# A change to a kernel

A Trainium2 kernel in raw Bass. Each change is traced through the code before it is run; then its result is given, and at the end why.

## The inputs

From the reference program:

~~~python
kernel_name = 'mk_decoder_postln_d1_seqx_r4_8f1ff5'
~~~

The reference program's inputs, by name, type and shape:

~~~text
x: float32 [32, 256, 256]
ctx_1024: float32 [32, 256, 256]
mask_BxS2_bk1: bool [32, 256]
L0_attn_ln1_w: float32 [4, 256]
L0_attn_conv_w: float32 [4, 256, 4]
L0_attn_conv_b: float32 [4, 256]
L0_attn_wi: float32 [4, 4, 64, 64]
L0_attn_wf: float32 [4, 4, 64, 64]
L0_attn_wz: float32 [4, 4, 64, 64]
L0_attn_wo: float32 [4, 4, 64, 64]
L0_attn_rker: float32 [4, 4, 64, 4, 64]
L0_attn_cell_b: float32 [4, 4, 4, 64]
L0_attn_gn_w: float32 [4, 256]
L0_attn_ln2_w: float32 [4, 256]
L0_attn_ff_up: float32 [4, 256, 672]
L0_attn_ff_down: float32 [4, 336, 256]
L0_attn_post_w: float32 [256]
L0_xattn_Wq: float32 [256, 1024]
L0_xattn_Wkv: float32 [256, 2048]
L0_xattn_Wo: float32 [1024, 256]
L0_xattn_bo: float32 [256]
L0_ffn_w_gate: float32 [1024, 256]
L0_ffn_w_up: float32 [1024, 256]
L0_ffn_w_down: float32 [256, 1024]
~~~

## The kernel

This version passes the check below. Parts that the changes do not touch are left out, as marked.

~~~python
from contextlib import ExitStack
import concourse.bass as bass
from concourse import mybir
F32 = mybir.dt.float32
F16 = mybir.dt.float16
BF16 = mybir.dt.bfloat16
U8 = mybir.dt.uint8
U32 = mybir.dt.uint32
ACT = mybir.ActivationFunctionType
ALU = mybir.AluOpType
AX_X = mybir.AxisListType.X
P = 128
B, S, D = 32, 256, 256
LAYERS, DH, TAPS, UP = 4, 64, 4, 336
HEADS = D // DH
HALF = D // P
# ... lines 17 to 30 stand in the diff
INNER = AHEADS * ADH
APAIRS = AHEADS // 2
FF = 1024
KT = S // P
CLIP = 5.0
SCALE = ADH ** -0.5
ROUND = 1.5 * 2.0 ** 23
ENGINES, DMA = 4, 16
LOG_EXP = "natural_log_exp_and_others"
SLOTS = 2
QT = S // P
SHARED = 8
def carried(nc, ctx, a):
    def sb(name, shape, dt=F32):
        return ctx.enter_context(nc.sbuf_tensor(name, shape, dt))
    k = {"gate": sb("gate", [P, QT, FF]), "hidden": sb("hidden_f32", [P, QT, FF]), "scores": sb("scores", [P, SHARED, 2 * S]),
         "sums": sb("exps_of_both_halves", [P, SHARED, S]), "x": sb("x_tokens", [P, SLOTS, QT, D]),
         "context": sb("context_features", [P, SLOTS, HALF, S]), "ff": sb("ff_raw", [P, 3, HALF * FF]),
         "post": sb("post_scale", [P, D]), "bo": sb("bo", [P, D]), "mask": sb("mask_words", [P, KT * B // 4], U32),
         "loaded": ctx.enter_context(nc.semaphore("weights2_loaded")),
         "batch_loaded": [ctx.enter_context(nc.semaphore(f"batch_loaded{i}")) for i in range(SLOTS)]}
    def flat(t):
        return t.rearrange("p a n -> p (a n)")
    pieces = [(k["mask"][:], a["mask"]), (k["post"][:], a["post"].broadcast_to([P, D])), (k["bo"][:], a["bo"].broadcast_to([P, D]))]
    for n in range(HALF):
        for c in range(0, INNER, 512):
            at = n * INNER + c
            pieces.append((flat(k["gate"][:])[:, at:at + 512], a["wq"][:, n, c:c + 512]))
            pieces.append((flat(k["hidden"][:])[:, at:at + 512], a["wkv"][:, n, c:c + 512]))
            pieces.append((flat(k["scores"][:])[:, at:at + 512], a["wkv"][:, n, INNER + c:INNER + c + 512]))
# ... lines 61 to 66 left out
    for i in range(SLOTS):
        k["pieces"].append((k["x"][:, i], a["x"][0:S, i:i + 1, :].rearrange("(q p) o d -> p q (o d)", p=P), k["batch_loaded"][i]))
        k["pieces"].append((k["context"][:, i], a["ctx"][:, :, i], k["batch_loaded"][i]))
    return k
def build(nc, a, out):
    x4 = nc.dram_tensor("x4_scratch", [STEPS, B, D], F32, kind="Internal").ap()
# ... lines 73 to 78 left out
def slstm(nc, ctx, a, x4, pieces):
    def sb(name, shape, dt=F32):
        return ctx.enter_context(nc.sbuf_tensor(name, shape, dt))
    def sem(name):
        return ctx.enter_context(nc.semaphore(name))
    bank = ctx.enter_context(nc.psum_tensor("banks", [P, 8, 512], F32))
    UPG, UPV, FD, CV = 4, 5, 6, 7
    wg = sb("gate_weights", [P, LAYERS, HALF, GATES, DH])
    rk = sb("recurrent_weights", [P, LAYERS, HALF, GATES, DH])
    up = sb("up_centred", [P, LAYERS, HALF, 2 * UP])
    down = sb("down", [UT, LAYERS, UTILES, D])
    conv_w = sb("conv_taps", [P, LAYERS, HALF, TAPS])
    conv_b = sb("conv_bias", [P, LAYERS, HALF])
    taps = sb("conv_taps_by_token", [P, TAPS, HALF, LAYERS, B])
    prod = sb("conv_products", [P, TAPS, HALF * P])
    part = sb("conv_partial_sums", [P, 2, TAPS + 1, HALF * P])
# ... lines 95 to 114 stand in the diff
    xo = sb("layer_outputs", [P, ORING, D])
    gnc = sb("centre_and_scale", [P, LAYERS, HALF, DH])
    centre = sb("centre_of_head", [P, DH])
    h = sb("h", [P, D])
    half_r = sb("half_cell_ratio", [P, D])
    ls = sb("log_normaliser", [P, D])
    v = sb("log_normaliser_minus_i", [P, D])
    fb = sb("softplus_logs", [P, D])
    sf = sb("softplus_of_minus_f", [P, D])
# ... lines 124 to 134 stand in the diff
    gl, hid = sb("gelu_of_gate", [P, UP]), sb("hidden", [P, UP])
    ht = sb("h_features", [P, HALF, P])
    xst = sb("convolved_features", [P, HALF, P])
    xnt = sb("normed_features", [P, NRING, HALF, P])
    xmt = sb("after_cell_features", [P, HALF, P])
    hidt = sb("hidden_features1", [UT, UTILES, P])
    w_loaded, w_step, up_means, w_ready = sem("weights_loaded"), sem("weights_step"), sem("up_means"), sem("weights_ready")
    made, const_made, zeroed = sem("constants_begun"), sem("constants_made"), sem("state_zeroed")
# ... lines 143 to 171 stand in the diff
        return ap.rearrange("p (h d) -> p h d", h=HEADS)
    def group(l):
        return slice(32 * l, 32 * l + 32)
    LOADS = 10
    FIRST_PIECE = 40
    with nc.Block() as block:
        @block.sync
        def _(sy):
            for dst, src in ((wg, a["gate_w"]), (rk, a["rker"]), (up, a["ff_up"]), (down, a["ff_down"]), (conv_w, a["conv_w"]), (conv_b, a["conv_b"]),
# ... lines 181 to 203 stand in the diff
                    sy.dma_start(dst, src).then_inc(done, DMA)
            sy.wait_ge(x_loaded, STEPS * DMA)
            sy.wait_ge(x_moved, STEPS * DMA)
            sy.wait_ge(x_stored, STEPS * DMA)
        @block.tensor
        def _(pe):
            def transposes(b, at, src, done):
                for n in range(HALF):
                    mm = nc.tensor.transpose(bank[:, b, at + n * P:at + (n + 1) * P], src[:, n * P:(n + 1) * P], ident[:])
                mm.then_inc(done, 1)
            def by_head(j, w, src, g0, g1):
                for n in range(HALF):
                    for l in range(LAYERS):
                        for odd in range(2):
                            r = slice(DH * odd, DH * odd + DH)
                            at = n * GATES * DH
                            mm = nc.tensor.matmul(bank[group(l), 2 * (j % 2) + odd, at + g0 * DH:at + g1 * DH], src[r, n, group(l)],
# ... lines 221 to 234 stand in the diff
                            r = slice(DH * odd, DH * odd + DH)
# ... lines 236 to 270 stand in the diff
                    for n in range(HALF):
                        mm = nc.tensor.matmul(bank[:, 2 * l + m, 0:UP], mean_w[:], up[:, l, n, m * UP:(m + 1) * UP], start=n == 0,
                                              stop=n == HALF - 1)
            mm.then_inc(up_means, 1)
# ... lines 275 to 367 stand in the diff
            dve.sem_inc(zeroed, 1)
            dve.wait_ge(w_loaded, DMA * LOADS)
            for l in range(LAYERS):
                for m in range(HALF):
                    nc.vector.tensor_scalar(up[:, l, m, :], up[:, l, m, :], ln2[:, l, m:m + 1], None, ALU.mult).then_inc(w_step, 1)
                    n += 1
            assert n == UP_SCALED, n
            dve.wait_ge(const_made, 4)
            for l in range(LAYERS):
                for m in range(HALF):
                    w_ = wg[:, l, m, 2:4, :].rearrange("p g d -> p (g d)")
                    nc.vector.tensor_scalar(w_, w_, ln1[:, l, m:m + 1], None, ALU.mult).then_inc(w_step, 1)
            nc.vector.scalar_tensor_tensor(out=conv_w[:], in0=conv_w[:], scalar=0.5, in1=ln1[:][:, :, :, None].broadcast_to(
                [P, LAYERS, HALF, TAPS]), op0=ALU.mult, op1=ALU.mult).then_inc(w_step, 1)
            for w_ in (wg, rk):
                f_ = w_[:].rearrange("p l h g d -> p (l h) g d")[:, :, 1, :]
                nc.vector.tensor_scalar(f_, f_, -1.0, None, ALU.mult).then_inc(w_step, 1)
            for r in (0, 64):
                nc.vector.tensor_scalar(centre[r:r + DH, :], ident[r:r + DH, r:r + DH], -1.0 / DH, None, ALU.add).then_inc(w_step, 1)
            n += LAYERS * HALF + 5
            dve.wait_ge(w_step, n)
            nc.vector.tensor_tensor(gnc[:].rearrange("p l n d -> p (l n) d"), gnc[:].rearrange("p l n d -> p (l n) d"),
                                    centre[:, None, :].broadcast_to([P, LAYERS * HALF, DH]), ALU.mult).then_inc(w_step, 1)
            n += 1
            for k in range(TAPS):
                w_ = conv_w[:, :, :, TAPS - 1 - k].rearrange("p l n -> p n l")
                nc.vector.tensor_copy(taps[:, k], w_[:, :, :, None].broadcast_to([P, HALF, LAYERS, B])).then_inc(w_step, 1)
            for turn_ in range(2):
                for k in range(TAPS + 1):
                    b_ = conv_b[:].rearrange("p l n -> p n l")
                    nc.vector.tensor_scalar(part[:, turn_, k].rearrange("p (n l b) -> p n l b", n=HALF, l=LAYERS),
                                            b_[:, :, :, None].broadcast_to([P, HALF, LAYERS, B]), 0.5, None, ALU.mult).then_inc(w_step, 1)
            n += TAPS + 2 * (TAPS + 1)
            f_ = rows[:, 0:1024].rearrange("p (h g d) -> p h g d", h=HEADS, g=GATES)[:, :, 1, :]
            nc.vector.tensor_scalar(f_, f_, -1.0, None, ALU.mult).then_inc(bias_made, 1)
            nc.vector.tensor_reduce(part_of[:], which[:].rearrange("p g k -> p k g"), AX_X, ALU.add).then_inc(bias_made, 1)
# ... lines 404 to 406 left out
            nc.vector.scalar_tensor_tensor(out=rows_rest[:], in0=rows[:], scalar=ROW_SCALE, in1=rows_hi[:], op0=ALU.mult,
                                           op1=ALU.subtract).then_inc(bias_made, 1)
# ... lines 409 to 411 left out
            nc.vector.tensor_tensor(rows_lo[:], rows_rest[:], rows_mid[:], ALU.subtract).then_inc(bias_made, 1)
            nc.vector.tensor_scalar(bias[0:3 * LAYERS], rows_hi[:], part_of[:, 0:1], None, ALU.mult).then_inc(bias_made, 1)
            dve.wait_ge(bias_made, 7)
            nc.vector.scalar_tensor_tensor(out=bias[0:3 * LAYERS], in0=rows_mid[:], scalar=part_of[:, 1:2], in1=bias[0:3 * LAYERS], op0=ALU.mult,
                                           op1=ALU.add).then_inc(bias_made, 1)
            dve.wait_ge(bias_made, 8)
            nc.vector.scalar_tensor_tensor(out=bias[0:3 * LAYERS], in0=rows_lo[:], scalar=part_of[:, 2:3], in1=bias[0:3 * LAYERS], op0=ALU.mult,
                                           op1=ALU.add).then_inc(bias_made, 1)
            nc.vector.tensor_scalar(pick16[0:3 * LAYERS], pick[:], 1.0 / ROW_SCALE, None, ALU.mult).then_inc(bias_made, 1)
            dve.wait_ge(up_means, 1)
            for l in range(LAYERS):
                for m in range(HALF):
                    w_ = up[:, l, m, :].rearrange("p (k n) -> p k n", k=2)
                    nc.vector.tensor_tensor(w_, w_, bank[:, 2 * l:2 * l + 2, 0:UP], ALU.subtract).then_inc(w_step, 1)
                    n += 1
            dve.wait_ge(w_step, n)
            for b in (UPG, UPV):
                nc.vector.memset(bank[:, b, :], 0.0).then_inc(w_step, 1)
                n += 1
            dve.wait_ge(w_step, n)
# ... lines 432 to 512 stand in the diff
            nc.gpsimd.memset(onesr[:], 1.0).then_inc(made, 1)
            pool.wait_ge(made, 2)
            nc.gpsimd.affine_select(out=ident[:], in_=ones[:], compare_op=ALU.is_equal, fill=0.0, base=0,
                                    pattern=[[1, P]], channel_multiplier=-1).then_inc(const_made, 1)
            nc.gpsimd.affine_select(out=which[:], in_=onesr[:, 0:3 * LAYERS].rearrange("p (g k) -> p g k", k=3), compare_op=ALU.is_equal, fill=0.0,
                                    base=0, pattern=[[3, LAYERS], [1, 3]], channel_multiplier=-1).then_inc(const_made, 1)
            nc.gpsimd.affine_select(out=pick[:].rearrange("p (g b) -> p g b", b=B), in_=onesr[:].rearrange("p (g b) -> p g b", b=B),
                                    compare_op=ALU.is_ge, fill=0.0, base=0, pattern=[[-3, LAYERS], [0, B]],
                                    channel_multiplier=1).then_inc(const_made, 1)
            pool.wait_ge(const_made, 3)
            nc.gpsimd.affine_select(out=pick[:].rearrange("p (g b) -> p g b", b=B), in_=pick[:].rearrange("p (g b) -> p g b", b=B),
# ... lines 524 to 547 stand in the diff
    def sem(name):
        return ctx.enter_context(nc.semaphore(name))
    SLOTS = 2
    QT = S // P
    RING, QUADS = 8, AHEADS // 4
    SCORES, UBANKS, OUTB, FFB = 3, 5, 5, 6
    AV, DEN = SCORES, SCORES + 1
# ... lines 555 to 558 left out
    bank = ctx.enter_context(nc.psum_tensor("banks2", [P, 8, 512], F32))
    w_hi = sb("qkv_weights_hi", [P, 3, HALF, INNER], F16)
    w_lo = sb("qkv_weights_lo", [P, 3, HALF, INNER], F16)
    wo_hi, wo_lo = sb("wo_hi", [P, APAIRS, D], F16), sb("wo_lo", [P, APAIRS, D], F16)
    gate, hf, pr, psum, xt, cb, ff_raw, post, bo, mask_words = [kept[n] for n in (
        "gate", "hidden", "scores", "sums", "x", "context", "ff", "post", "bo", "mask")]
# ... lines 565 to 574 left out
    eps = sb("eps2", [P, 1])
# ... lines 576 to 580 left out
    xc_hi = sb("batch_inputs_hi", [P, SLOTS, 2, HALF, S], F16)
    xc_lo = sb("batch_inputs_lo", [P, SLOTS, 2, HALF, S], F16)
# ... lines 583 to 587 left out
    ot = sb("attended", [P, 2, 2, S])
# ... lines 589 to 591 left out
    stat = sb("bn_stats", [P, QT, 6])
    mv = sb("mean_var", [P, QT, 2])
    lrstd, rstd = sb("log_rstd2", [P, QT]), sb("rstd2", [P, QT])
# ... lines 595 to 604 left out
    hqt = sb("hidden_features", [P, QT, FF // P, P], BF16)
# ... lines 606 to 617 left out
    unit_ready, hi_done, lo_done, v_done = sem("unit_ready"), sem("unit_hi_done"), sem("unit_lo_done"), sem("v_done")
# ... lines 619 to 622 left out
    rstd_step, x2_done, quant_step = sem("rstd_step"), sem("x2_done"), sem("quant_step")
    xqt_ready, xqt_done = sem("xqt_ready"), sem("xqt_done")
    gu_ready, gate_done, h_done, hquant_step = sem("gu_ready"), sem("gate_done"), sem("h_done"), sem("hquant_step")
    hqt_ready, hqt_done = sem("hqt_ready"), sem("hqt_done")
    down_ready, z_done, zmv_done, zrstd_step, res_done = (sem("down_ready"), sem("z_done"), sem("zmv_done"),
# ... lines 628 to 649 left out
    with nc.Block() as block:
# ... lines 651 to 729 left out
        def _(pe):
            def unit(j, u):
# ... lines 732 to 749 left out
                src = 0 if m == 0 else 1
                parts = ((w_hi, xc_hi), (w_lo, xc_hi), (w_hi, xc_lo))
                if m < 2:
                    for i in range(2):
                        for part, (w_, x_) in enumerate(parts):
                            for h in range(HALF):
                                mm = nc.tensor.matmul(bank[:, b, i * S:(i + 1) * S],
                                                      w_[:, m, h, (2 * n + i) * P:(2 * n + i + 1) * P], x_[:, j % SLOTS, src, h, :],
                                                      start=part == 0 and h == 0, stop=part == 2 and h == HALF - 1)
                else:
                    kt, c = n // 2, n % 2
                    for part, (w_, x_) in enumerate(parts):
                        for h in range(HALF):
                            mm = nc.tensor.matmul(bank[:, b, :], x_[:, j % SLOTS, src, h, kt * P:(kt + 1) * P],
# ... lines 764 to 766 left out
            def scores(j, pair):
# ... lines 768 to 771 left out
                for kt in range(KT):
                    for part, (k_, q_) in enumerate(((k_hi, q_hi), (k_lo, q_hi), (k_hi, q_lo))):
                        for hh in range(2):
                            r = slice(ADH * hh, ADH * (hh + 1))
                            mm = nc.tensor.matmul(bank[:, (2 * pair + hh) % SCORES, kt * S:(kt + 1) * S],
# ... lines 777 to 1371 left out
~~~

## The check

Each version is built for the chip and then run in the instruction-level simulator with its race detector on. The run must end, and the outputs must be finite and agree with the reference within bounds. A version can fail by a data race, a semaphore race, a deadlock, NaN or inf, wrong values, a read of memory that it has not written, or a refusal by the build. The simulator fills memory that was never written with NaN and refuses most reads of bytes that still belong to an earlier tile.

## Change 1, to the kernel above

~~~diff
--- before.py
+++ after.py
@@ -17,14 +17,16 @@
 GATES = 4
 UT = 112
 UTILES = UP // UT
-LAG = 7
-LEAD = 4
-STEPS = 284
-FIRST = LEAD + 3 * LAG + 3
+LAG = 6
+LN1_BEHIND, OUT_BEHIND = 4, 3
+LEAD = LAG - LN1_BEHIND
+FIRST = LEAD + 3 * LAG + OUT_BEHIND
+STEPS = S + FIRST
+STARTED = LEAD + 3 * LAG + 1
 XROWS = STEPS + 2
-XRING, NRING, MRING, ORING = 7, 4, 4, 4
+XRING, NRING, MRING, ORING = 6, 4, 4, 4
 ROW_SCALE = 16.0
-UP_SCALED = 34
+UP_SCALED = 39
 EPS = 1e-5
 NEVER = -1e30
 AHEADS, ADH = 16, 64
@@ -95,20 +97,20 @@
     ln1 = sb("ln1_scale", [P, LAYERS, HALF])
     ln2 = sb("ln2_scale", [P, LAYERS, HALF])
     BIAS = 2 * 512
+    H_SCALE = DH ** -0.5
     rows = sb("bias_rows", [3 * LAYERS, BIAS])
     rows_rest = sb("bias_rows_rest", [3 * LAYERS, BIAS])
     rows_hi, rows_mid, rows_lo = (sb("bias_hi", [3 * LAYERS, BIAS], F16), sb("bias_mid", [3 * LAYERS, BIAS], F16),
                                   sb("bias_lo", [3 * LAYERS, BIAS], F16))
-    bias = sb("bias_parts", [64, BIAS], F16)
+    bias = sb("bias_parts", [P, BIAS], F16)
     which = sb("which_part_of", [3 * LAYERS, LAYERS, 3])
     part_of = sb("which_part", [3 * LAYERS, 3])
     ones = sb("ones", [P, P])
     onesr = sb("ones_rows", [3 * LAYERS, P])
     pick = sb("layer_of_row", [3 * LAYERS, P])
-    pick16 = sb("layer_of_row16", [64, P], F16)
+    pick16 = sb("layer_of_row16", [P, P], F16)
     ident = sb("identity", [P, P])
     mean_w = sb("mean_over_features", [P, P])
-    eps = sb("eps", [P, 1])
     begun = sb("quarter_when_begun", [P, STEPS])
     never = sb("never_when_not_begun", [P, STEPS])
     xr = sb("layer_inputs", [P, XRING, D])
@@ -124,11 +126,14 @@
     dl = sb("minus_decay_logit", [P, D])
     spb = sb("growth_logs", [P, D])
     sp = sb("growth", [P, D])
-    zt, td, ot = sb("tanh_z", [P, D]), sb("tanh_half_d", [P, D]), sb("tanh_half_o", [P, D])
-    stat = sb("bn_stats1", [P, HEADS, 6])
+    td = sb("tanh_half_d", [P, D])
     stat2, stat1 = sb("bn_stats_ln2", [P, 6]), sb("bn_stats_ln1", [P, 6])
-    mv = sb("mean_var1", [P, HEADS + 2, 2])
-    lrs, rs = sb("log_rstd", [P, HEADS + 2]), sb("rstd", [P, HEADS + 2])
+    moments = sb("moments", [P, 18])
+    head_stat, mv2, mv1 = moments[:, 0:12].rearrange("p (n k) -> p n k", k=6), moments[:, 13:15], moments[:, 16:18]
+    variances = moments[:].rearrange("p (i k) -> p i k", k=3)[:, :, 2]
+    lrs, rstd = sb("log_rstd", [P, HEADS + 2]), sb("rstd", [P, HEADS + 2])
+    rs, rs2, rs1 = rstd[:, 0:HEADS], rstd[:, HEADS:HEADS + 1], rstd[:, HEADS + 1:HEADS + 2]
+    eps = sb("eps", [P, 1])
     yn = sb("cell_out", [P, D])
     xm = sb("after_cell", [P, MRING, D])
     xn, ct = sb("normed", [P, D]), sb("tanh_half_conv", [P, D])
@@ -143,29 +148,36 @@
     bias_made, bias_moved, first_gates = sem("bias_made"), sem("bias_moved"), sem("first_gates")
     first_x = sem("first_x_loaded")
     x_loaded, x_stored = sem("x_loaded"), sem("x4_stored")
-    ht_ready, rec_done, down_done = sem("ht_ready"), sem("recurrence_done"), sem("down_done")
-    xnt_ready, xmt_ready = sem("xnt_ready"), sem("xmt_ready")
-    conv_products, conv_done, conv_shifted = sem("conv_products"), sem("conv_done"), sem("conv_sums_shifted")
-    cen_ready, x_moved = sem("centred_ready"), sem("layer_inputs_moved")
-    hidt_ready, up_done, gates_in = sem("hidt_ready"), sem("up_done"), sem("gate_inputs_done")
-    sp_step, ht_copied, rstd_step, f_step = (sem("growth_logs_step"), sem("ht_copied"), sem("rstd_step1"),
-                                             sem("f_logs_step"))
+    xnt_ready, xmt_ready, ht_ready, hidt_ready = (sem("normed_transposed"), sem("after_cell_transposed"), sem("h_transposed"),
+                                                  sem("hidden_transposed"))
+    rec_done, cen_ready = sem("recurrence_done"), sem("centred_ready")
+    g_done, up_done, down_done = sem("gate_rows_done"), sem("up_done"), sem("down_done")
+    xnt_copied, xmt_copied, ht_copied, hidt_copied = (sem("normed_copied"), sem("after_cell_copied"), sem("h_copied"),
+                                                      sem("hidden_copied"))
+    growth_exp, growth_log, f_exp, f_log = sem("growth_exp"), sem("growth_log"), sem("f_exp"), sem("f_log")
+    log_rstd_done, rstd_done = sem("log_rstd_done"), sem("rstd_done")
     z_done, td_done, o_done, gelu_done, ct_done = (sem("tanh_z_done"), sem("tanh_d_done"), sem("tanh_o_done"),
                                                   sem("gelu_done"), sem("tanh_conv_done"))
-    xnt_copied, xmt_copied, hidt_copied = sem("xnt_copied"), sem("xmt_copied"), sem("hidt_copied")
-    gn_stat, gn_mv, ln2_stat, ln2_mv, ln1_stat, ln1_mv = (sem("gn_stat"), sem("gn_mean_var"), sem("ln2_stat"),
-                                                         sem("ln2_mean_var"), sem("ln1_stat"), sem("ln1_mean_var"))
-    grown, ls_done, xn_done, decay_step, d_ready = (sem("growth_done"), sem("normaliser_done"), sem("xn_done"),
-                                                    sem("decay_step"), sem("decay_ready"))
-    yn_done, xm_done, cell_step, h_done, hid_done, xs_done = (sem("yn_done"), sem("xm_done"), sem("cell_step"),
-                                                             sem("h_done1"), sem("hid_done"), sem("xs_done"))
-    xo_done = sem("layer_output_done")
-    cell = bank[:, FD, 0:D]
+    hid_done, grown, ls_done, v_done, sf_done, d_ready = (sem("hid_done"), sem("growth_done"), sem("normaliser_done"),
+                                                         sem("minus_i_done"), sem("softplus_done"), sem("decay_ready"))
+    gn_stat, ln2_stat, ln2_mv, ln1_stat, ln1_mv = [sem(n) for n in (
+        "gn_stat", "ln2_stat", "ln2_mean_var", "ln1_stat", "ln1_mean_var")]
+    yn_done, xm_done, xn_done, cell_added, cell_scaled, ratio_done, h_done, xs_done, xo_done = [sem(n) for n in (
+        "yn_done", "after_cell_done", "normed_done", "cell_added", "cell_scaled", "ratio_done", "h_done1", "convolved_done",
+        "layer_output_done")]
+    x_moved = sem("layer_inputs_moved")
+    taps_first, taps_second, taps_rest = sem("first_tap_done"), sem("second_tap_done"), sem("other_taps_done")
+    conv_done, sum2_done, sum3_done = sem("conv_done"), sem("sum_of_third_tap"), sem("sum_of_fourth_tap")
+    def gates_of(j):
+        q = 2 * (j % 2)
+        return bank[:, q:q + 2, :].rearrange("p r (n g d) -> p r n g d", n=HALF, g=GATES)
     def gate(j, g):
-        q = 2 * (j % 2)
-        return bank[:, q:q + 2, :].rearrange("p r (n g d) -> p (r n) g d", n=HALF, g=GATES)[:, :, g, :]
+        return gates_of(j).rearrange("p r n g d -> p (r n) g d")[:, :, g, :]
     def heads_of(ap, n):
         return ap.rearrange("p (r n d) -> p n r d", n=HALF, d=DH)[:, n]
+    def reach(engine, semaphore, count):
+        if count > 0:
+            engine.wait_ge(semaphore, count)
     def by_half(ap, order, halves_first=True):
         return ap.rearrange(f"p ({'n r d' if halves_first else order}) -> p {order}", r=2, n=HALF)
     def heads(ap):
@@ -181,23 +193,21 @@
                              (ln1, a["ln1"]), (ln2, a["ln2"]), (gnc, a["gn_w"]), (rows, a["bias"])):
                 sy.dma_start(dst[:], src).then_inc(w_loaded, DMA)
             sy.wait_ge(zeroed, 1)
-            sy.dma_start(xr[group(0), 3, :], a["x"][0]).then_inc(first_x, DMA)
+            sy.dma_start(xr[group(0), 0, :], a["x"][0]).then_inc(first_x, DMA)
             sy.wait_ge(bias_made, 10)
-            sy.dma_start(bias[32:32 + 3 * LAYERS, :], bias[0:3 * LAYERS, :]).then_inc(bias_moved, DMA)
-            sy.dma_start(pick16[32:32 + 3 * LAYERS, :], pick16[0:3 * LAYERS, :]).then_inc(bias_moved, DMA)
+            sy.dma_start(bias[64:64 + 3 * LAYERS, 512:BIAS], bias[0:3 * LAYERS, 512:BIAS]).then_inc(bias_moved, DMA)
+            sy.dma_start(pick16[64:64 + 3 * LAYERS, :], pick16[0:3 * LAYERS, :]).then_inc(bias_moved, DMA)
             sy.wait_ge(first_x, DMA)
             def row(rows_, j):
                 return rows_[j:j + 1].rearrange("o b d -> b (o d)")
             for j in range(STEPS):
-                if j > 0:
-                    sy.wait_ge(xm_done, j)
-                    sy.wait_ge(x_loaded, DMA * j)
-                sy.dma_start(xr[group(0), (j + 4) % XRING, :], row(a["x"], j + 1)).then_inc(x_loaded, DMA)
+                reach(sy, xm_done, j - 1)
+                reach(sy, x_loaded, DMA * j)
+                sy.dma_start(xr[group(0), (j + 1) % XRING, :], row(a["x"], j + 1)).then_inc(x_loaded, DMA)
                 sy.wait_ge(xo_done, j + 1)
-                if j > 0:
-                    sy.wait_ge(x_moved, DMA * j)
-                    sy.wait_ge(x_stored, DMA * j)
-                sy.dma_start(xr[32:128, (j + 3) % XRING, :], xo[0:96, j % ORING, :]).then_inc(x_moved, DMA)
+                reach(sy, x_moved, DMA * j)
+                reach(sy, x_stored, DMA * j)
+                sy.dma_start(xr[32:128, (j + 1) % XRING, :], xo[0:96, j % ORING, :]).then_inc(x_moved, DMA)
                 sy.dma_start(row(x4, j), xo[96:128, j % ORING, :]).then_inc(x_stored, DMA)
                 if 0 <= j - FIRST_PIECE < len(pieces):
                     dst, src, done = pieces[j - FIRST_PIECE]
@@ -221,14 +231,14 @@
                                                   w[r, l, n, g0:g1, :].rearrange("p g d -> p (g d)"), start=False, stop=True,
                                                   skip_group_check=True)
                 return mm
-            def add_bias(b, r, at, n):
-                rows_ = slice(32 * r, 32 * r + 3 * LAYERS)
-                return nc.tensor.matmul(bank[:, b, 0:n], pick16[rows_, :], bias[rows_, at:at + n], start=True, stop=False,
-                                        skip_group_check=True)
-            def recurrence(j):
-                pe.wait_ge(ht_copied, j + 1)
-                by_head(j, rk, ht, 0, GATES).then_inc(rec_done, 1)
-            def centred(j):
+            def add_bias(j):
+                for l in range(LAYERS):
+                    for odd in range(2):
+                        r = slice(DH * odd, DH * odd + DH)
+                        mm = nc.tensor.matmul(bank[group(l), 2 * (j % 2) + odd, :], pick16[r, group(l)], bias[r, 512 * odd:512 * odd + 512],
+                                              start=True, stop=False, skip_group_check=True)
+                return mm
+            def centred():
                 for n in range(HALF):
                     for l in range(LAYERS):
                         for odd in range(2):
@@ -236,35 +246,23 @@
                             at = UP + n * DH
                             mm = nc.tensor.matmul(bank[group(l), UPG + odd, at:at + DH], ht[r, n, group(l)], gnc[r, l, n, :],
                                                   start=n == 0, stop=True, skip_group_check=True)
-                mm.then_inc(cen_ready, 1)
-            def feed_down(j):
+                return mm
+            def feed_up(b, at):
+                for n in range(HALF):
+                    for l in range(LAYERS):
+                        mm = nc.tensor.matmul(bank[group(l), b, 0:UP], xmt[:, n, group(l)], up[:, l, n, at:at + UP], start=n == 0,
+                                              stop=n == HALF - 1, skip_group_check=True)
+                return mm
+            def feed_down():
                 for i in range(UTILES):
                     for l in range(LAYERS):
                         mm = nc.tensor.matmul(bank[group(l), FD, 0:D], hidt[:, i, group(l)], down[:, l, i, :],
                                               start=i == 0, stop=i == UTILES - 1, skip_group_check=True)
-                mm.then_inc(down_done, 1)
-            def gates_from_normed(j):
-                pe.wait_ge(ls_done, j + 1)
-                for odd in range(2):
-                    add_bias(2 * ((j + 1) % 2) + odd, odd, 512 * odd, 512)
-                by_head(j + 1, wg, xnt[:, (j - 2) % NRING], 2, GATES)
-            def gates_from_convolved(j):
-                if j > 0:
-                    pe.wait_ge(xs_done, j)
-                by_head(j + 1, wg, xst, 0, 2).then_inc(gates_in, 1)
-            def hidden_features(j):
-                pe.wait_ge(hid_done, j + 1)
-                pe.wait_ge(xmt_copied, j + 1)
+                return mm
+            def hidden_features():
                 for i in range(UTILES):
                     mm = nc.tensor.transpose(bank[0:UT, CV, i * P:(i + 1) * P], hid[:, i * UT:(i + 1) * UT], ident[:])
-                mm.then_inc(hidt_ready, 1)
-            def feed_up(b, at, n):
-                for l in range(LAYERS):
-                    mm = nc.tensor.matmul(bank[group(l), b, 0:UP], xmt[:, n, group(l)], up[:, l, n, at:at + UP], start=n == 0,
-                                          stop=n == HALF - 1, skip_group_check=True)
                 return mm
-            def feed_up_last():
-                feed_up(UPV, UP, 1).then_inc(up_done, 1)
             pe.wait_ge(w_step, UP_SCALED)
             for l in range(LAYERS):
                 for m in range(2):
@@ -275,93 +273,79 @@
             pe.wait_ge(w_ready, 1)
             pe.wait_ge(const_made, 4)
             pe.wait_ge(bias_moved, 2 * DMA)
-            for b in range(4):
-                mm = add_bias(b, b % 2, 512 * (b % 2), 512)
-            mm.then_inc(first_gates, 1)
+            add_bias(1).then_inc(first_gates, 1)
             for j in range(STEPS):
-                if j > 0:
-                    pe.wait_ge(h_done, 2 * j)
+                reach(pe, xm_done, j)
+                transposes(CV, D, xm[:, (j - 1) % MRING], xmt_ready)
+                transposes(CV, 0, xn, xnt_ready)
+                add_bias(j)
+                by_head(j, wg, xnt[:, (j - 1) % NRING], 2, GATES)
+                pe.wait_ge(xmt_copied, j + 1)
+                feed_up(UPG, 0).then_inc(g_done, 1)
+                pe.wait_ge(h_done, HALF * (j + 1))
                 transposes(FD, D, h, ht_ready)
-                if j > 0:
-                    feed_up_last()
-                recurrence(j)
-                centred(j)
-                pe.wait_ge(grown, j + 1)
-                if j > 0:
-                    pe.wait_ge(hidt_copied, j)
-                feed_down(j)
-                pe.wait_ge(xn_done, j + 1)
-                transposes(CV, 0, xn, xnt_ready)
-                gates_from_normed(j)
-                pe.wait_ge(xm_done, j + 1)
                 pe.wait_ge(xnt_copied, j + 1)
-                transposes(CV, D, xm[:, j % MRING], xmt_ready)
-                gates_from_convolved(j)
-                hidden_features(j)
-                feed_up(UPG, 0, 0)
-                feed_up(UPG, 0, 1)
-                feed_up(UPV, UP, 0)
-            feed_up_last()
+                hidden_features().then_inc(hidt_ready, 1)
+                pe.wait_ge(xs_done, j + 1)
+                by_head(j, wg, xst, 0, 2)
+                pe.wait_ge(ht_copied, j + 1)
+                by_head(j, rk, ht, 0, GATES).then_inc(rec_done, 1)
+                centred().then_inc(cen_ready, 1)
+                pe.wait_ge(hidt_copied, j + 1)
+                feed_down().then_inc(down_done, 1)
+                pe.wait_ge(yn_done, j + 1)
+                feed_up(UPV, UP).then_inc(up_done, 1)
             pe.wait_ge(up_done, STEPS)
         @block.scalar
         def _(act):
-            def copy(dst, src, done):
-                nc.scalar.activation(dst, src, ACT.Copy).then_inc(done, 1)
+            def copy(dst, src):
+                return nc.scalar.activation(dst, src, ACT.Copy)
             def both(ap):
                 return ap.rearrange("p n t -> p (n t)")
+            nc.scalar.preload_act_table(ACT.Gelu)
             act.wait_ge(first_gates, 1)
             for j in range(STEPS):
-                nc.scalar.preload_act_table_set(LOG_EXP)
-                if j > 0:
-                    act.wait_ge(d_ready, j)
-                    act.wait_ge(grown, j)
-                nc.scalar.activation(spb[:], dl[:], ACT.Exp).then_inc(sp_step, 1)
-                act.wait_ge(ht_ready, j + 1)
-                copy(both(ht[:]), bank[:, FD, D:], ht_copied)
-                act.wait_ge(sp_step, 2 * j + 1)
-                act.wait_ge(ht_copied, j + 1)
-                nc.scalar.activation(bank[:, FD, D:], spb[:], ACT.Ln, bias=1.0).then_inc(sp_step, 1)
-                act.wait_ge(gn_mv, HEADS * (j + 1))
-                if j > 0:
-                    act.wait_ge(ln2_mv, j)
-                    act.wait_ge(ln1_mv, j)
-                nc.scalar.activation(lrs[:], mv[:, :, 1], ACT.Ln, bias=eps[:]).then_inc(rstd_step, 1)
-                act.wait_ge(rstd_step, 2 * j + 1)
-                nc.scalar.activation(rs[:], lrs[:], ACT.Exp, scale=-0.5).then_inc(rstd_step, 1)
-                act.wait_ge(rec_done, j + 1)
-                nc.scalar.activation(heads(fb[:]), gate(j, 1), ACT.Exp).then_inc(f_step, 1)
-                act.wait_ge(f_step, 2 * j + 1)
-                nc.scalar.activation(fb[:], fb[:], ACT.Ln, bias=1.0).then_inc(f_step, 1)
-                nc.scalar.preload_act_table(ACT.Gelu)
-                if j > 0:
-                    act.wait_ge(up_done, j)
-                act.wait_ge(yn_done, j + 1)
-                nc.scalar.activation(gl[:], bank[:, UPG, 0:UP], ACT.Gelu, scale=rs[:, HEADS:HEADS + 1]).then_inc(gelu_done, 1)
-                act.wait_ge(xnt_ready, j + 1)
-                copy(both(xnt[:, j % NRING]), bank[:, CV, 0:D], xnt_copied)
-                act.wait_ge(decay_step, 2 * j + 2)
-                nc.scalar.activation(heads(zt[:]), gate(j, 2), ACT.Tanh).then_inc(z_done, 1)
                 act.wait_ge(d_ready, j + 1)
                 nc.scalar.activation(td[:], dl[:], ACT.Tanh, scale=-0.5).then_inc(td_done, 1)
-                act.wait_ge(xmt_ready, j + 1)
-                copy(both(xmt[:]), bank[:, CV, D:], xmt_copied)
-                nc.scalar.activation(heads(ot[:]), gate(j, 3), ACT.Tanh, scale=0.5).then_inc(o_done, 1)
+                reach(act, yn_done, j)
+                reach(act, rstd_done, j)
+                nc.scalar.activation(gl[:], bank[:, UPG, 0:UP], ACT.Gelu, scale=rs2).then_inc(gelu_done, 1)
+                act.wait_ge(xnt_ready, j + 1)
+                copy(both(xmt[:]), bank[:, CV, D:]).then_inc(xmt_copied, 1)
+                copy(both(xnt[:, j % NRING]), bank[:, CV, 0:D]).then_inc(xnt_copied, 1)
                 act.wait_ge(conv_done, j + 1)
                 nc.scalar.activation(ct[:], part[:, j % 2, 0], ACT.Tanh).then_inc(ct_done, 1)
+                nc.scalar.preload_act_table_set(LOG_EXP)
+                nc.scalar.activation(spb[:], dl[:], ACT.Exp).then_inc(growth_exp, 1)
+                act.wait_ge(growth_exp, j + 1)
+                act.wait_ge(h_done, HALF * (j + 1))
+                nc.scalar.activation(gate(j - 1, 1), heads(spb[:]), ACT.Ln, bias=1.0).then_inc(growth_log, 1)
                 act.wait_ge(hidt_ready, j + 1)
-                copy(both(hidt[:]), bank[0:UT, CV, 0:UTILES * P], hidt_copied)
-            act.wait_ge(hidt_copied, STEPS)
+                copy(both(hidt[:]), bank[0:UT, CV, 0:UTILES * P]).then_inc(hidt_copied, 1)
+                act.wait_ge(ln1_mv, j + 1)
+                nc.scalar.activation(lrs[:], variances, ACT.Ln, bias=eps[:]).then_inc(log_rstd_done, 1)
+                act.wait_ge(log_rstd_done, j + 1)
+                nc.scalar.activation(rstd[:], lrs[:], ACT.Exp, scale=-0.5).then_inc(rstd_done, 1)
+                act.wait_ge(rec_done, j + 1)
+                nc.scalar.activation(heads(fb[:]), gate(j, 1), ACT.Exp).then_inc(f_exp, 1)
+                act.wait_ge(f_exp, j + 1)
+                nc.scalar.activation(fb[:], fb[:], ACT.Ln, bias=1.0).then_inc(f_log, 1)
+                nc.scalar.preload_act_table(ACT.Gelu)
+                act.wait_ge(sf_done, j + 1)
+                nc.scalar.activation(gate(j, 3), gate(j, 3), ACT.Tanh, scale=0.5).then_inc(o_done, 1)
+                nc.scalar.activation(gate(j, 2), gate(j, 2), ACT.Tanh).then_inc(z_done, 1)
+            act.wait_ge(z_done, STEPS)
         @block.vector
         def _(dve):
             n = 0
             for buf, val in ((xr, 0.0), (h, 0.0), (half_r, 0.0), (ls, NEVER), (dl, 0.0), (xm, 0.0), (xst, 0.0), (prod, 0.0), (hid, 0.0),
-                             (hidt, 0.0), (xnt, 0.0), (xmt, 0.0), (yn, 0.0), (mv, 0.0), (eps, EPS), (mean_w, 1.0 / D), (begun, 0.25),
-                             (never, 0.0)):
+                             (hidt, 0.0), (xnt, 0.0), (xmt, 0.0), (gl, 0.0), (xn, 0.0), (v, 0.0), (sf, 0.0), (rstd, 0.0), (eps, EPS), (bias, 0.0), (pick16, 0.0),
+                             (mean_w, 1.0 / D), (begun, 0.25 * H_SCALE), (never, 0.0)):
                 nc.vector.memset(buf[:], val).then_inc(w_step, 1)
                 n += 1
             dve.wait_ge(w_step, n)
             for l in range(LAYERS):
-                nc.vector.memset(begun[group(l), 0:LAG * l + LEAD], 0.0).then_inc(w_step, 1)
+                nc.vector.memset(begun[group(l), 0:LAG * l + LEAD + 1], 0.0).then_inc(w_step, 1)
                 nc.vector.memset(never[group(l), 0:LAG * l + LEAD + 1], NEVER).then_inc(w_step, 1)
                 n += 2
             dve.wait_ge(w_step, n)
@@ -432,81 +416,82 @@
             dve.wait_ge(bias_made, 10)
             dve.sem_inc(w_ready, 1)
             dve.wait_ge(first_gates, 1)
+            dve.wait_ge(first_x, DMA)
+            def ratio_to_h(j, n):
+                return nc.vector.scalar_tensor_tensor(out=h[:, n * P:(n + 1) * P].rearrange("p (r d) -> p r d", r=2),
+                                                      in0=gates_of(j - 1)[:, :, n, 3, :], scalar=1.0, in1=heads_of(half_r[:], n),
+                                                      op0=ALU.add, op1=ALU.mult)
             for j in range(STEPS):
-                if j > 0:
-                    dve.wait_ge(h_done, 2 * j)
-                for i in range(HEADS):
-                    at = P * (i % HALF) + DH * (i // HALF)
-                    nc.vector.bn_stats(stat[:, i, :], h[:, at:at + DH]).then_inc(gn_stat, 1)
-                dve.wait_ge(gn_stat, HEADS * (j + 1))
-                for i in range(HEADS):
-                    nc.vector.bn_aggr(mv[:, i, :], stat[:, i, :]).then_inc(gn_mv, 1)
-                dve.wait_ge(sp_step, 2 * j + 2)
-                nc.vector.scalar_tensor_tensor(out=sp[:], in0=bank[:, FD, D:], scalar=40.0, in1=dl[:], op0=ALU.min,
+                cell = gate(j - 1, 2)
+                reach(dve, sf_done, j)
+                nc.vector.scalar_tensor_tensor(out=dl[:], in0=v[:], scalar=-60.0, in1=sf[:], op0=ALU.max,
+                                               op1=ALU.subtract).then_inc(d_ready, 1)
+                reach(dve, xm_done, j)
+                nc.vector.bn_stats(stat2[:], xm[:, (j - 1) % MRING]).then_inc(ln2_stat, 1)
+                reach(dve, z_done, j)
+                nc.vector.scalar_tensor_tensor(out=cell, in0=heads(half_r[:]), scalar=-2.0 / H_SCALE, in1=cell, op0=ALU.mult,
+                                               op1=ALU.add).then_inc(cell_added, 1)
+                dve.wait_ge(cell_added, j + 1)
+                dve.wait_ge(td_done, j + 1)
+                nc.vector.scalar_tensor_tensor(out=cell, in0=heads(td[:]), scalar=1.0, in1=cell, op0=ALU.add,
+                                               op1=ALU.mult).then_inc(cell_scaled, 1)
+                dve.wait_ge(ln2_stat, j + 1)
+                nc.vector.bn_aggr(mv2, stat2[:]).then_inc(ln2_mv, 1)
+                dve.wait_ge(cell_scaled, j + 1)
+                nc.vector.scalar_tensor_tensor(out=heads(half_r[:]), in0=cell,
+                                               scalar=0.25 * H_SCALE if j >= STARTED else begun[:, j:j + 1],
+                                               in1=heads(half_r[:]), op0=ALU.mult, op1=ALU.add).then_inc(ratio_done, 1)
+                dve.wait_ge(ratio_done, j + 1)
+                ratio_to_h(j, 0).then_inc(h_done, 1)
+                dve.wait_ge(gelu_done, j + 1)
+                reach(dve, up_done, j)
+                nc.vector.scalar_tensor_tensor(out=hid[:], in0=bank[:, UPV, 0:UP], scalar=rs2, in1=gl[:], op0=ALU.mult,
+                                               op1=ALU.mult).then_inc(hid_done, 1)
+                ratio_to_h(j, 1).then_inc(h_done, 1)
+                dve.wait_ge(ct_done, j + 1)
+                nc.vector.scalar_tensor_tensor(out=xst[:].rearrange("p n t -> p (n t)"), in0=ct[:], scalar=1.0, in1=part[:, j % 2, 0],
+                                               op0=ALU.add, op1=ALU.mult).then_inc(xs_done, 1)
+                reach(dve, x_moved, DMA * j)
+                reach(dve, x_loaded, DMA * j)
+                nc.vector.bn_stats(stat1[:], xr[:, j % XRING, :]).then_inc(ln1_stat, 1)
+                dve.wait_ge(ht_ready, j + 1)
+                nc.vector.tensor_scalar(ht[:].rearrange("p n t -> p (n t)"), bank[:, FD, D:], 1.0 / H_SCALE, None,
+                                        ALU.mult).then_inc(ht_copied, 1)
+                for n in range(HALF):
+                    dve.wait_ge(h_done, HALF * j + n + 1)
+                    nc.vector.bn_stats(head_stat[:, n, :], h[:, n * P:(n + 1) * P].rearrange("p (r d) -> p d r", r=2)).then_inc(gn_stat, 1)
+                dve.wait_ge(ln1_stat, j + 1)
+                nc.vector.bn_aggr(mv1, stat1[:]).then_inc(ln1_mv, 1)
+                dve.wait_ge(growth_log, j + 1)
+                nc.vector.scalar_tensor_tensor(out=heads(sp[:]), in0=gate(j - 1, 1), scalar=40.0, in1=heads(dl[:]), op0=ALU.min,
                                                op1=ALU.max).then_inc(grown, 1)
                 dve.wait_ge(grown, j + 1)
-                nc.vector.scalar_tensor_tensor(out=heads(ls[:]), in0=heads(sp[:]), scalar=never[:, j:j + 1],
-                                               in1=gate(j - 1, 0), op0=ALU.add, op1=ALU.add).then_inc(ls_done, 1)
-                dve.wait_ge(rstd_step, 2 * j + 2)
-                nc.vector.tensor_scalar(by_half(xn[:], "r n d"), by_half(xr[:, (j + 2) % XRING, :], "r n d", False), mv[:, HEADS + 1, 0:1], rs[:, HEADS + 1:HEADS + 2],
+                if j < STARTED:
+                    nc.vector.scalar_tensor_tensor(out=heads(ls[:]), in0=heads(sp[:]), scalar=never[:, j:j + 1], in1=gate(j - 1, 0),
+                                                   op0=ALU.add, op1=ALU.add).then_inc(ls_done, 1)
+                else:
+                    nc.vector.tensor_tensor(heads(ls[:]), heads(sp[:]), gate(j - 1, 0), ALU.add).then_inc(ls_done, 1)
+                dve.wait_ge(rstd_done, j + 1)
+                nc.vector.tensor_scalar(by_half(xn[:], "r n d"), by_half(xr[:, j % XRING, :], "r n d", False), mv1[:, 0:1], rs1,
                                         ALU.subtract, ALU.mult).then_inc(xn_done, 1)
-                dve.wait_ge(f_step, 2 * j + 1)
-                dve.wait_ge(ls_done, j + 1)
-                nc.vector.tensor_tensor(heads(v[:]), heads(ls[:]), gate(j, 0), ALU.subtract).then_inc(decay_step, 1)
-                dve.wait_ge(f_step, 2 * j + 2)
-                nc.vector.scalar_tensor_tensor(out=heads(sf[:]), in0=heads(fb[:]), scalar=40.0, in1=gate(j, 1),
-                                               op0=ALU.min, op1=ALU.max).then_inc(decay_step, 1)
-                dve.wait_ge(decay_step, 2 * j + 2)
-                nc.vector.scalar_tensor_tensor(out=dl[:], in0=v[:], scalar=-60.0, in1=sf[:], op0=ALU.max,
-                                               op1=ALU.subtract).then_inc(d_ready, 1)
                 dve.wait_ge(cen_ready, j + 1)
                 nc.vector.tensor_tensor(yn[:].rearrange("p (r n d) -> p r n d", r=2, n=HALF),
                                         bank[:, UPG:UPG + 2, UP:UP + P].rearrange("p r (n d) -> p r n d", n=HALF),
-                                        rs[:, 0:HEADS].rearrange("p (r n) -> p r n", r=2)[:, :, :, None].broadcast_to(
+                                        rs.rearrange("p (n r) -> p r n", n=HALF)[:, :, :, None].broadcast_to(
                                             [P, 2, HALF, DH]), ALU.mult).then_inc(yn_done, 1)
+                dve.wait_ge(f_exp, j + 1)
+                dve.wait_ge(ls_done, j + 1)
+                nc.vector.tensor_tensor(heads(v[:]), heads(ls[:]), gate(j, 0), ALU.subtract).then_inc(v_done, 1)
+                dve.wait_ge(f_log, j + 1)
+                nc.vector.scalar_tensor_tensor(out=heads(sf[:]), in0=heads(fb[:]), scalar=40.0, in1=gate(j, 1), op0=ALU.min,
+                                               op1=ALU.max).then_inc(sf_done, 1)
+                dve.wait_ge(yn_done, j + 1)
+                nc.vector.tensor_tensor(xm[:, j % MRING], yn[:], xr[:, (j - 3) % XRING, :], ALU.add).then_inc(xm_done, 1)
                 dve.wait_ge(down_done, j + 1)
-                if j >= ORING:
-                    dve.wait_ge(x_moved, DMA * (j - ORING + 1))
-                    dve.wait_ge(x_stored, DMA * (j - ORING + 1))
+                reach(dve, x_moved, DMA * (j - ORING + 1))
+                reach(dve, x_stored, DMA * (j - ORING + 1))
                 nc.vector.tensor_tensor(xo[:, j % ORING], bank[:, FD, 0:D], xm[:, (j - 2) % MRING], ALU.add).then_inc(xo_done, 1)
-                dve.wait_ge(yn_done, j + 1)
-                nc.vector.tensor_tensor(xm[:, j % MRING], yn[:], xr[:, (j - 2) % XRING, :], ALU.add).then_inc(xm_done, 1)
-                dve.wait_ge(gelu_done, j + 1)
-                nc.vector.scalar_tensor_tensor(out=hid[:], in0=bank[:, UPV, 0:UP], scalar=rs[:, HEADS:HEADS + 1], in1=gl[:],
-                                               op0=ALU.mult, op1=ALU.mult).then_inc(hid_done, 1)
-                dve.wait_ge(z_done, j + 1)
-                dve.wait_ge(xo_done, j + 1)
-                nc.vector.scalar_tensor_tensor(out=cell, in0=half_r[:], scalar=-2.0, in1=zt[:], op0=ALU.mult,
-                                               op1=ALU.add).then_inc(cell_step, 1)
-                dve.wait_ge(td_done, j + 1)
-                dve.wait_ge(cell_step, 3 * j + 1)
-                nc.vector.scalar_tensor_tensor(out=cell, in0=td[:], scalar=1.0, in1=cell, op0=ALU.add,
-                                               op1=ALU.mult).then_inc(cell_step, 1)
-                dve.wait_ge(cell_step, 3 * j + 2)
-                nc.vector.scalar_tensor_tensor(out=half_r[:], in0=cell, scalar=begun[:, j:j + 1], in1=half_r[:], op0=ALU.mult,
-                                               op1=ALU.add).then_inc(cell_step, 1)
-                dve.wait_ge(o_done, j + 1)
-                dve.wait_ge(cell_step, 3 * j + 3)
-                for n in range(HALF):
-                    nc.vector.scalar_tensor_tensor(out=h[:, n * P:(n + 1) * P].rearrange("p (r d) -> p r d", r=2), in0=heads_of(ot[:], n),
-                                                   scalar=1.0, in1=heads_of(half_r[:], n), op0=ALU.add,
-                                                   op1=ALU.mult).then_inc(h_done, 1)
-                dve.wait_ge(ct_done, j + 1)
-                dve.wait_ge(gates_in, j + 1)
-                nc.vector.scalar_tensor_tensor(out=xst[:].rearrange("p n t -> p (n t)"), in0=ct[:], scalar=1.0, in1=part[:, j % 2, 0],
-                                               op0=ALU.add, op1=ALU.mult).then_inc(xs_done, 1)
-                dve.wait_ge(xm_done, j + 1)
-                nc.vector.bn_stats(stat2[:], xm[:, j % MRING]).then_inc(ln2_stat, 1)
-                dve.wait_ge(ln2_stat, j + 1)
-                nc.vector.bn_aggr(mv[:, HEADS, :], stat2[:]).then_inc(ln2_mv, 1)
-                dve.wait_ge(x_moved, DMA * (j + 1))
-                if j > 0:
-                    dve.wait_ge(x_loaded, DMA * j)
-                nc.vector.bn_stats(stat1[:], xr[:, (j + 3) % XRING, :]).then_inc(ln1_stat, 1)
-                dve.wait_ge(ln1_stat, j + 1)
-                nc.vector.bn_aggr(mv[:, HEADS + 1, :], stat1[:]).then_inc(ln1_mv, 1)
-            dve.wait_ge(xs_done, STEPS)
-            dve.wait_ge(ln1_mv, STEPS)
+            dve.wait_ge(xo_done, STEPS)
         @block.gpsimd
         def _(pool):
             nc.gpsimd.memset(ones[:], 1.0).then_inc(made, 1)
@@ -524,24 +509,25 @@
                                     compare_op=ALU.is_ge, fill=0.0, base=2, pattern=[[3, LAYERS], [0, B]],
                                     channel_multiplier=-1).then_inc(const_made, 1)
             pool.wait_ge(w_ready, 1)
+            def products(i, n, j):
+                return nc.gpsimd.tensor_tensor(prod[:, i:i + n], xnt[:, j % NRING].rearrange("p n t -> p (n t)")[:, None, :].broadcast_to(
+                    [P, n, HALF * P]), taps[:, i:i + n].rearrange("p k n l b -> p k (n l b)"), ALU.mult)
             for j in range(STEPS):
-                new, old = part[:, j % 2], part[:, 1 - j % 2]
-                if j > 0:
-                    pool.wait_ge(conv_products, 3 * j)
-                    pool.wait_ge(conv_shifted, 2 * j)
+                new, old = part[:, j % 2], part[:, (j + 1) % 2]
+                reach(pool, taps_rest, j)
+                nc.gpsimd.tensor_tensor(new[:, 3], prod[:, 3], new[:, 4], ALU.add).then_inc(sum3_done, 1)
+                reach(pool, xnt_copied, j)
+                reach(pool, conv_done, j)
+                products(1, 1, j - 1).then_inc(taps_second, 1)
+                products(0, 1, j - 1).then_inc(taps_first, 1)
+                pool.wait_ge(taps_first, j + 1)
+                reach(pool, sum2_done, j)
                 nc.gpsimd.tensor_tensor(new[:, 0:2], prod[:, 0:2], old[:, 1:3], ALU.add).then_inc(conv_done, 1)
-                pool.wait_ge(xn_done, j + 1)
-                nc.gpsimd.tensor_tensor(new[:, 2], prod[:, 2], old[:, 3], ALU.add).then_inc(conv_shifted, 1)
-                pool.wait_ge(d_ready, j + 1)
-                nc.gpsimd.tensor_tensor(new[:, 3], prod[:, 3], old[:, 4], ALU.add).then_inc(conv_shifted, 1)
+                nc.gpsimd.tensor_tensor(new[:, 2], prod[:, 2], old[:, 3], ALU.add).then_inc(sum2_done, 1)
                 pool.wait_ge(xnt_copied, j + 1)
-                pool.wait_ge(conv_done, j + 1)
-                pool.wait_ge(conv_shifted, 2 * j + 2)
-                for i, n, after, count in ((0, 1, xm_done, j + 1), (1, 1, cell_step, 3 * j + 1), (2, 2, xs_done, j + 1)):
-                    pool.wait_ge(after, count)
-                    nc.gpsimd.tensor_tensor(prod[:, i:i + n], xnt[:, j % NRING].rearrange("p n t -> p (n t)")[:, None, :].broadcast_to(
-                        [P, n, HALF * P]), taps[:, i:i + n].rearrange("p k n l b -> p k (n l b)"), ALU.mult).then_inc(conv_products, 1)
-            pool.wait_ge(conv_products, 3 * STEPS)
+                pool.wait_ge(sum2_done, j + 1)
+                products(2, 2, j).then_inc(taps_rest, 1)
+            pool.wait_ge(taps_rest, STEPS)
 def attend_and_feed(nc, ctx, a, x4, out, kept):
     def sb(name, shape, dt=F32):
         return ctx.enter_context(nc.sbuf_tensor(name, shape, dt))
~~~

### Trace

1. Hunks in diff order.
 - Constants: LAG 6, LEAD 2, FIRST 23, STEPS 279, STARTED 21, XRING 6, UP_SCALED 39.
 - Buffers: `bias` and `pick16` grow to 128 rows; `moments` replaces `mv`; `rstd` is sliced; `zt` and `ot` go.
 - Semaphores renamed and split; `gates_of` and `reach` added.
 - Sync: bias moved to row 64; xr slots shifted.
 - PE: new order, K=64 `add_bias`, banks 0-3 gates, 4/5 up, 6 FD, 7 CV.
 - ACT: tanh in place in PSUM; growth log goes to `gate(j-1,1)`.
 - DVE: h scaled by `H_SCALE` = 1/8, head statistics straight from bn_stats, new order.
 - Pool: tap products split across steps.

2. Counts. The memset list holds 9 + 11 + 3 = 23 entries, plus 8 group memsets and 8 `up` scalings: 39, so the assertion holds. LAG: xm of token t is made at step t+3, xo reads `xm[(j-2) % MRING]` at t+5, and the move lands in slot j+1 = t+6. That agrees with LAG 6. Layer 3 emits token t at t+5+18 = t+23 = FIRST+t, and 256+23 = 279. FIRST's consumers in the second stage are left out.

3. Is the first token gated correctly? xn of token t is made at step t, transposed and copied at t+1, read as `xnt[:, (j-1) % NRING]` at t+2, and its cell update is at t+3. `begun` is zero on steps 0..2 for layer 0, on 0..20 for layer 3. At j=2 ls is near -1e30, so v is clamped to -60 in dl at j=3, tanh gives 1, growth is 0, and ls(3) = i(token 0). STARTED = 21 matches the end of both masks. Earlier steps keep half_r at 0, so xo stays 0 and later layers' conv sees zeros.

4. Does the xr ring of 6 clash? Sync step j loads slot (j+1)%6, whose old content j-5 is last read by xm at step j-2; `reach(sy, xm_done, j - 1)` covers exactly that. At j=2 the load writes slot 3, read as zeros by xm at step 0, and waits for 1. At j=100 slot 5 receives row 101; row 95 was last read by step 98, and the wait is 99. At j=278 the row is 279, below XROWS 281. x_loaded, x_moved and x_stored each have one DMA in flight, since every issue follows a wait for the full previous count. The counts therefore cannot be met early.

5. Bias. `add_bias` reads K=64 rows of `pick16` and `bias`. Rows 12..63 and 76..127 are zero by memset; rows 64..75 come by DMA from columns 512:1024, after `bias_made` 10, and PE waits 2*16. Each quadrant of each bank gets one start=True, and the row tiles 0 and 64 write different banks. This closes.

6. First trip in PSUM. `add_bias(1)` fills banks 2 and 3, and j=0 reads gate(-1) there: finite. begun = 0 and half_r = 0, so h is 0. UPG and UPV were memset, and the gelu scale `rs2` is zero from the memset of rstd. xn, xm, v, sf and xst are zeroed. FD and CV are written by transposes, and FD's lower half by `feed_down`, before reads. No unwritten byte appears.

7. Gate banks, step j. PE writes banks of j after xm_done j. The last DVE reads of gate(j-2) lie in step j-1 before its xm. ACT writes gate(j-1,1) after h_done 2(j+1), and DVE touches those banks again only after growth_log. ACT tanh on gate(j,3), gate(j,2) waits sf_done j+1; DVE returns after z_done. By then PE is in the other pair. No collision.

8. Banks 4 and 5. gelu at j reads UPG; yn_done j implies centred(j-1), hence the earlier feed_up (matmuls complete in program order). PE's next feed_up waits xmt_copied j+1, issued on ACT after gelu. hid waits up_done j; centred(j) waits ht_copied, which DVE issues after hid. feed_up(UPV) waits yn_done j+1. xmt is overwritten only after xnt_ready j+1, after feed_up(UPV) of j-1.

9. Banks 6 and 7. hidden_features overwrites CV 0:384 after both copies. It has no hid_done wait: is hid ready? `ratio_to_h(j, 1)` follows hid on DVE's strict FIFO, and PE waits for its second h_done. FD: xo(j-1) precedes h_done of j; feed_down follows ht_copied, as rec_done and centred stand behind that wait on PE. Next CV writes follow hidt_copied.

10. Deadlock. DVE needs td, z, gelu for h; gelu needs yn of j-1. PE's h transpose needs g_done work, xmt_copied, available after gelu. ct precedes ACT's h_done wait, so xst proceeds; conv_done needs xnt_copied j only. ln1_mv, rstd, cen_ready, yn, down, xo follow without a cycle: down needs hidt_copied, which ACT gives before rstd. xo(j) needs only moves through j-4; stats at j+1 need move j, issued after xo_done j+1.

11. Pool. conv at j uses prod[0:2] of xnt(j-1), prod[2:4] of the same token made at j-1. sum3_done is never waited: is old[3] stale? Its write begins step j-1; a later Pool instruction, `taps_rest` of j-1, is waited at the head of j. The Trainium skill's GPSIMD page has each core start an instruction as soon as it finishes its share of the one before, and gives completion only when all cores finish, so that wait covers it. `part[j%2,0]` is rewritten at j+2 after xnt_copied j+2, which ACT issues after d_ready j+2, behind xst(j).

12. Values. h is h/8; ht multiplies by 8. Update: 0.25/8·(1+td)·(z-16·half_r), consistent with the scaled state. Interleaving r in `"p (r d) -> p d r"` puts one head in even and one in odd elements. `variances` picks indices 2, 5, 8, 11, 14, 17: four third entries of bn_stats, then mv2 and mv1 variance. If the third entry is count times variance, 64·var/64 = var, matching EPS. The Trainium skill does not say this layout or whether the two-dimensional input is accepted; the chosen 64**-0.5 fits it exactly. rs is ordered (n r), and yn rearranges it so.

13. Operands. Each added DVE operation has one PSUM tensor input, outputs to PSUM are fp32, and Pool touches only SBUF. Same-engine reads after writes carry waits or a later completion: dl waits sf_done after v; lrs waits its log.

14. Forecast: no ordered-access fault or cycle was found. The riskiest new access is the direct use of bn_stats output as four head variances, supported by the line `H_SCALE = DH ** -0.5`; among orders, hid before its transpose closes with `pe.wait_ge(h_done, HALF * (j + 1))`. A pass is expected.

Verdict before the run: it passes the check (chance of passing: 83 in 100).

### Result

The version passed the check. It also gave the right result on a Trainium2 chip.

## Why change 1 passed

A near version failed with a data race:

~~~text
RaceCondition: Single-core race (core 0)
READ(layer_inputs) without proper synchronization with prior op WRITE(layer_inputs) that updates first_x_loaded to 16, but this READ only waited on first_x_loaded >= 0. The prior op is SDMA packets on HWDGE queue of SP (qSPDynamicHW) engines 0,1,2,3,4,5,6,7,8,9,10,11,12,13,14,15 (#10 on engine 0).
Prior Instruction I-63 :  SP DMACopy wait:S[state_zeroed]>=1 out=[dt.float32@layer_inputs_set:[[1536, 32], [1, 256]]] in=[dt.float32@in_x_set:[[256, 32], [1, 256]]] queue=qSPDynamicHW mode=Copy oob_is_err=True cce_op=AluOpType.bypass single_packet=False ant_dge_precooked=True  update:S[first_x_loaded]+=16
[cut]
~~~

From that version to this one:

~~~diff
--- before.py
+++ after.py
@@ -417,4 +417,5 @@
             dve.sem_inc(w_ready, 1)
             dve.wait_ge(first_gates, 1)
+            dve.wait_ge(first_x, DMA)
             def ratio_to_h(j, n):
                 return nc.vector.scalar_tensor_tensor(out=h[:, n * P:(n + 1) * P].rearrange("p (r d) -> p r d", r=2),
~~~

The tightest place is the first read of layer 0's first token. After the change the sync queue loads it with `sy.dma_start(xr[group(0), 0, :], a["x"][0]).then_inc(first_x, DMA)`. At j = 0 the DVE reads that slot in `nc.vector.bn_stats(stat1[:], xr[:, j % XRING, :])`. The waits before that read, `reach(dve, x_moved, DMA * j)` and `reach(dve, x_loaded, DMA * j)`, have count 0, and `reach` then emits nothing. Sync's own `sy.wait_ge(first_x, DMA)` holds back only sync. The one line that orders the DVE is `dve.wait_ge(first_x, DMA)`.

The near version differs by exactly that line. Its message names the DMA into `layer_inputs` (32 rows of 256, no slot offset, so slot 0) and a READ that "only waited on first_x_loaded >= 0". The reading instruction is not printed; likely it is that `bn_stats`.

Before the change the token sat in slot 3. The loop's first read of it, at j = 0, followed `dve.wait_ge(x_moved, DMA * (j + 1))`, and sync issued that move only after its own wait on `first_x`.

The message sets the DMA's full 16 against the read's 0; the Trainium skill's DMA page says that only the full 16 means all data landed. From j = 1 the nonzero counts imply it.

The trace in hindsight. The forecast was right, but no step reached the line that the near version lacks. Step 4 checks the `xr` ring for overwriting and for early counts, yet never asks who orders the load of slot 0 before the j = 0 read; `first_x` appears in no step.

Step 13 is false: "Each added DVE operation has one PSUM tensor input". The count is at most one: `bn_stats` of `xr`, the `xn` operation and `xst` have none. Its legality conclusion stands.

Step 12 rested on a guess, the third `bn_stats` entry being count times variance; the right results in the check and on the chip support it and show that the build accepts the operand. Steps 7 to 11 recount correctly.

To carry over. When a change leaves a ring's read at iteration 0 behind waits whose counts are zero there, check that the reading engine waits on the semaphore of the separate first load, or on something issued after another engine's wait on it.
